# A change to a kernel

A Trainium2 kernel in raw Bass. Each change is traced through the code before it is run; then its result is given, and at the end why.

## The inputs

The reference program's inputs, by name, type and shape:

~~~text
x: float32 [16, 64, 256]
ctx_2048: float32 [16, 64, 256]
L0_xattn_w_in: float32 [192, 64]
L0_xattn_b_in: float32 [192]
L0_xattn_w_out: float32 [64, 64]
L0_xattn_b_out: float32 [64]
L0_xattn_w_ct: float32 [64, 64]
L0_xattn_b_ct: float32 [64]
L0_ffn_gate_w: float32 [8, 256]
L0_ffn_w1: float32 [8, 128, 256]
L0_ffn_w2: float32 [8, 256, 128]
L0_ffn_w3: float32 [8, 128, 256]
L0_ffn_ws1: float32 [128, 256]
L0_ffn_ws2: float32 [256, 128]
L0_ffn_ws3: float32 [128, 256]
~~~

## The kernel

This version passes the check below. Parts that the changes do not touch are left out, as marked.

~~~python
from contextlib import ExitStack
import concourse.bass as bass
from concourse import mybir
F32 = mybir.dt.float32
BF16 = mybir.dt.bfloat16
U32 = mybir.dt.uint32
ALU = mybir.AluOpType
ACT = mybir.ActivationFunctionType
P = 128
B, C, T = 16, 64, 256
PAIRS = B * C // P
HALVES = 4 * PAIRS
H, D = 8, 8
HG = 4
BAND = 64
W = P + BAND
NE, INTER = 8, 128
PARTS = 3
SPAN = PARTS * D
MROW = 96
EPS = 1e-5
NEG = -3.0e38
SLOTS = 5
LOADS = 3
TURNS = 2 * PARTS - 1
LOOP_LO, LOOP_HI = 2, PAIRS - 2
def experts_of(s):
    return [NE] if s == 0 else [2 * s - 2, 2 * s - 1]
class Link:
    def __init__(self, eng, sem):
        self.eng, self.sem, self.base, self.n = eng, sem, 0, 0
    def __call__(self, ins):
        self.n += 1
        ins.then_inc(self.sem, 1)
        return self.n
    def at(self, n=None):
        return self.base + (n or self.n)
    def enter(self, i, per):
        self.start, self.per = self.base + self.n, per
        self.base, self.n = (i - LOOP_LO) * per + self.start, 0
    def leave(self):
        assert self.n == self.per, f"{self.n} links in an iteration"
        self.base, self.n = self.start + (LOOP_HI - LOOP_LO) * self.per, 0
def build(nc, x, ctx_in, w_qk, b_qk, w_v, b_v, w_o, w_ct, b_ct, w_gate, w_1, w_3, w_2, out):
    with ExitStack() as st:
        def sb(name, shape, dt=F32):
            return st.enter_context(nc.sbuf_tensor(name, shape, dt))
        def ps(name, shape):
            return st.enter_context(nc.psum_tensor(name, shape, F32))
        def sem(name):
            return st.enter_context(nc.semaphore(name))
        s_ps = ps("s_ps", [P, 2, 512])
        st_ps = ps("st_ps", [P, 2, 512])
        h_ps = ps("h_ps", [P, 512])
        y_ps = ps("y_ps", [P, 512])
        pv_ps = ps("pv_ps", [P, 512])
        m_ps = ps("m_ps", [P, 512])
        q_dram = nc.dram_tensor("q_parts", (2, PARTS, D * H, T), BF16, kind="Internal").ap()
        k_dram = nc.dram_tensor("k_parts", (2, TURNS, D * H, T), BF16, kind="Internal").ap()
# ... lines 60 to 63 left out
        wo = sb("wo", [P, 2, C])
        wct = sb("wct", [P, P])
        bct = sb("bct", [P, 1])
        gw = sb("gw", [P, 2, NE])
        w1 = sb("w1", [P, 2, (NE + 1) * INTER])
        w3 = sb("w3", [P, 2, (NE + 1) * INTER])
        w2 = sb("w2", [P, NE + 1, T])
# ... lines 71 to 101 left out
        xn2 = sb("xn2", [P, T])
        xn2T = sb("xn2T", [P, 2, P])
        gT = sb("gT", [NE, P])
        gtop, gdif, gexp, gsum, grec = (sb("gtop", [P, 8]), sb("gdif", [P, NE]), sb("gexp", [P, NE]),
                                        sb("gsum", [P, 1]), sb("grec", [P, 1]))
        prob, ptop, pidx, pidf = sb("prob", [P, NE]), sb("ptop", [P, 8]), sb("pidx", [P, 8], U32), sb("pidf", [P, 2])
        pick, comb, combT, crow, cb = (sb("pick", [P, 2, NE]), sb("comb", [P, NE]), sb("combT", [NE, P]),
                                       sb("crow", [1, NE * P]), sb("cb", [P, NE * P]))
        th = sb("th", [P, 2 * P])
        u = sb("u", [P, 2, 2 * P])
        h3 = sb("h3", [P, 2, 2 * P])
        g = sb("g", [P, 2, 2 * P])
        gwt = sb("gwt", [P, 2, 2, P])
        res = sb("res", [P, T])
        NAMES = """x_in ctx_in w_qk_in w_v_in w_o_in w_ct_in w_gate_in w_ffn_in parts_out row_in crow_in out_done
            consts_ready head_ready mrest_ready mid_ready dup_ready x2k_ready zeros_ready ident_ready ks_ready
            ve1_ready rs1_ready xn_ready v_done vnext_ready v_ready qk_done part1_ready rest_ready part2_ready parts_ready
            s_done max_done mparts_ready mt_done mt_ready st_done exp_done band_done pv_done pv_read
            oT_ready o_done y_ready ct_done x2_ready ve2_ready rs2_ready xn2_ready xt_done xt_ready
            gt_done gt_ready g_done gdif_ready gexp_ready comb_ready combt_done combt_ready cb_ready
            up_done tanh_done silu_ready branch_ready hidden_ready gated_ready down_done res_ready
            dve_link pool_link held_sync held_pool held_vector held_tensor held_scalar""".split()
        S = {n: sem(n) for n in NAMES}
        loaded = [sem(f"loaded{j}") for j in range(4)]
        def at(r, value):
            i, low = r
            return value(i) if value(low) > 0 else 0
        def run(eng, body, link=None, per=0):
            for i in range(-1, LOOP_LO):
                body((i, i))
            with eng.Fori(LOOP_LO, LOOP_HI) as i:
                if link:
                    link.enter(i, per)
                body((i, LOOP_LO))
                if link:
                    link.leave()
            for i in range(LOOP_HI, PAIRS + 2):
                body((i, i))
        def has_half(k):
            return 0 <= k < HALVES
        def has_pair(p):
            return 0 <= p < PAIRS
        def buffer_free(o, s):
            return lambda i: SLOTS * (i + o) + {0: 0, 1: -1}.get(s, s - 1)
        block = st.enter_context(nc.Block())
        @block.sync
        def _(sp):
            sp.dma_start(xin[:, :], x[0:P, :]).then_inc(S["x_in"], 16)
            sp.dma_start(wqk[:, :, :], w_qk).then_inc(S["w_qk_in"], 16)
            sp.dma_start(bqk[:, :], b_qk).then_inc(S["w_qk_in"], 16)
            sp.dma_start(wv[:, :], w_v).then_inc(S["w_v_in"], 16)
            sp.dma_start(bv[:, :, :], b_v.to_broadcast([P, 2 * P])).then_inc(S["w_v_in"], 16)
            sp.dma_start(w1[:, :, :], w_1.rearrange("(c p) e -> p c e", p=P)).then_inc(S["w_ffn_in"], 16)
            def later_weights():
                sp.dma_start(wo[:, :, :], w_o).then_inc(S["w_o_in"], 16)
                sp.dma_start(wct[:, :], w_ct).then_inc(S["w_ct_in"], 16)
                sp.dma_start(bct[:, :], b_ct).then_inc(S["w_ct_in"], 16)
                sp.dma_start(gw[:, :, :], w_gate.rearrange("(c p) e -> p c e", p=P)).then_inc(S["w_gate_in"], 16)
                sp.dma_start(w3[:, :, :], w_3.rearrange("(c p) e -> p c e", p=P)).then_inc(S["w_ffn_in"], 16)
            def stacks(i, low, off):
                slot = off % 4
                b, hh = slot // 2, slot % 2
                pair = (i + off // 4, low + off // 4)
                sp.wait_ge(S["st_done"], at((i, low), lambda i: 4 * (4 * i + off - 4 + 1))).then_inc(S["held_sync"], 1)
                sp.wait_ge(S["parts_out"], at(pair, lambda p: 16 * 4 * (p + 1))).then_inc(S["held_sync"], 1)
                if pair[1] == 0:
                    sp.wait_ge(S["zeros_ready"], 2 + slot // 2)
                    sp.wait_ge(S["ks_ready"], 1 + slot // 2)
                for dst, src, turn in ((qs, q_dram, 0), (ks, k_dram, D)):
                    v0 = src[b].rearrange("a (d h) t -> (a d) (h t)", h=H)[0:SPAN, HG * hh * T:HG * (hh + 1) * T]
                    three = bass.AP(tensor=v0.tensor, offset=v0.offset, ap=[[turn * H * T, PARTS], [H * T, SPAN], [1, HG * T]])
                    sp.dma_start(dst[0:PARTS * SPAN, slot, :, :].rearrange("r h t -> r (h t)"), three).then_inc(loaded[slot], 16)
                sp.dma_start(qs[MROW:MROW + PARTS, slot, :, :], zrows[:, :].rearrange("a (h t) -> a h t", h=HG)).then_inc(loaded[slot], 16)
            def body(r):
                i, low = r
                for j in range(4):
                    klow = 4 * low + j
                    if j != 1 and has_half(klow + 3):
                        stacks(i, low, j + 3)
                    if j == 1 and has_pair(low + 2):
                        sp.wait_ge(S["xn_ready"], at(r, lambda i: i + 2)).then_inc(S["held_sync"], 1)
                        sp.dma_start(xin[:, :], x[bass.ds((i + 2) * P, P), :]).then_inc(S["x_in"], 16)
                    if has_half(klow + 1):
                        off = j + 1
                        slot, par = off % 4, off % 2
                        sp.wait_ge(S["mt_ready"], at(r, lambda i: 4 * i + off + 1)).then_inc(S["held_sync"], 1)
                        dst = qs[MROW:MROW + PARTS, slot, :, :].rearrange("a h (q t) -> a (h q) t", q=2)
                        sp.dma_start(dst, mt[:, par, :]).then_inc(S["row_in"], 16)
                    if j == 1 and has_half(klow + 3):
                        stacks(i, low, j + 3)
                    if j == 3 and low == -1:
                        later_weights()
                    if j == 1 and low == 0:
                        sp.dma_start(w2[:, :, :], w_2).then_inc(S["w_ffn_in"], 16)
                    if j == 2 and has_pair(low):
                        sp.wait_ge(S["x2_ready"], at(r, lambda i: i)).then_inc(S["held_sync"], 1)
                        sp.dma_start(ctx[:, :], ctx_in[bass.ds(i * P, P), :]).then_inc(S["ctx_in"], 16)
                        sp.dma_start(xres[:, :], x[bass.ds(i * P, P), :]).then_inc(S["ctx_in"], 16)
                    if j == 0 and has_pair(low + 1):
                        sp.wait_ge(S["parts_ready"], at(r, lambda i: i + 2)).then_inc(S["held_sync"], 1)
                        sp.wait_ge(S["dup_ready"], at(r, lambda i: i + 2)).then_inc(S["held_sync"], 1)
                        sp.wait_ge(loaded[3], at(r, lambda i: 16 * LOADS * (i + 1))).then_inc(S["held_sync"], 1)
                        for b in range(2):
                            for t, (dram, n) in enumerate(((q_dram, PARTS), (k_dram, TURNS))):
                                sp.dma_start(dram[b].rearrange("a r t -> r a t"),
                                             parts[C * b:C * b + C, t, 0:n, :]).then_inc(S["parts_out"], 16)
                    if j == 2 and has_pair(low - 2):
                        sp.wait_ge(S["res_ready"], at(r, lambda i: i - 1)).then_inc(S["held_sync"], 1)
                        sp.dma_start(out[bass.ds((i - 2) * P, P), :], res[:, :]).then_inc(S["out_done"], 16)
                    if j == 3 and has_pair(low - 1):
                        sp.wait_ge(S["combt_ready"], at(r, lambda i: i)).then_inc(S["held_sync"], 1)
                        sp.wait_ge(S["cb_ready"], at(r, lambda i: i - 1)).then_inc(S["held_sync"], 1)
                        sp.dma_start(crow[:, :].rearrange("a (e t) -> a e t", e=NE), combT[:, :]).then_inc(S["crow_in"], 16)
            run(sp, body)
            sp.wait_ge(S["out_done"], 16 * (PAIRS + 1))
        @block.scalar
        def _(act):
            def exp(r, j, n):
                i, low = r
                kt, g0 = n // 2, 2 * (n % 2)
                act.wait_ge(S["st_done"], at(r, lambda i: 4 * (4 * i + j) + n + 1))
                if n == 0:
                    act.wait_ge(S["pv_done"], at(r, lambda i: 4 * i + j - 1))
                act.activation(pt[:, j % 2, kt, g0:g0 + 2, :], st_ps[:, n % 2, 0:2 * W].rearrange("p (h w) -> p h w", h=2),
                               ACT.Exp, scale=float(D) ** -0.5).then_inc(S["exp_done"], 1)
            def max_rows(r, j):
                act.wait_ge(S["mt_done"], at(r, lambda i: 4 * i + j + 2))
                if has_half(4 * r[1] + j):
                    act.wait_ge(S["st_done"], at(r, lambda i: 4 * (4 * i + j) + 2))
                act.wait_ge(S["row_in"], at(r, lambda i: 16 * (4 * i + j)))
                act.copy(mt[:, (j + 1) % 2, :], st_ps[0:PARTS * 2 * HG, 1, 2 * W:]).then_inc(S["mt_ready"], 1)
            def tanh(r, o, s):
                n = len(experts_of(s)) * P
                act.wait_ge(S["up_done"], at(r, lambda i: SLOTS * (i + o) + s + 1))
                act.wait_ge(S["silu_ready"], at(r, lambda i: SLOTS * (i + o) + s))
                act.activation(th[:, 0:n], h_ps[:, 0:n], ACT.Tanh, scale=0.5).then_inc(S["tanh_done"], 1)
                act.wait_ge(S["hidden_ready"], at(r, buffer_free(o, s)))
                act.activation(h3[:, s % 2, 0:n], h_ps[:, 2 * P:2 * P + n], ACT.Identity, scale=0.5).then_inc(S["branch_ready"], 1)
            def body(r):
                i, low = r
                mid, tail, new = has_pair(low - 1), has_pair(low - 2), has_pair(low + 1)
                for j in range(4):
                    here = has_half(4 * low + j)
                    if here:
                        exp(r, j, 0)
                    if j == 0 and new:
                        act.wait_ge(S["qk_done"], at(r, lambda i: i + 2))
                        act.wait_ge(S["parts_out"], at(r, lambda i: 16 * 4 * (i + 1)))
                        for t in range(2):
                            act.activation(parts[:, t, 0, :], m_ps[:, T * t:T * t + T], ACT.Identity,
                                           bias=bqk[:, t:t + 1]).then_inc(S["part1_ready"], 1)
                    if has_half(4 * low + j + 1):
                        max_rows(r, j)
                    if here:
                        exp(r, j, 1)
                    if j == 0 and new:
                        act.wait_ge(S["rest_ready"], at(r, lambda i: i + 2))
                        act.copy(parts[:, :, 1, :], rest[:, :, :]).then_inc(S["part2_ready"], 1)
                    if j == 0 and new:
                        act.wait_ge(S["part2_ready"], at(r, lambda i: i + 2))
                        act.copy(parts[:, 1, PARTS:TURNS, :], parts[:, 1, 0:TURNS - PARTS, :]).then_inc(S["dup_ready"], 1)
                    if j == 0 and has_pair(low):
                        act.wait_ge(S["vnext_ready"], at(r, lambda i: i + 1))
                        act.wait_ge(S["pv_done"], at(r, lambda i: 4 * i))
                        act.copy(v[:, :, :, :, 0:D].rearrange("p a b h d -> p (a b h) d"),
                                 vnext[:, :, :].rearrange("p a (h d) -> p (a h) d", d=D)).then_inc(S["v_ready"], 1)
                    if j == 0 and tail:
                        tanh(r, -2, 3)
                    if j == 1 and tail:
                        tanh(r, -2, 4)
                    if j == 2 and mid:
                        act.wait_ge(S["xt_done"], at(r, lambda i: i))
                        act.wait_ge(S["up_done"], at(r, lambda i: SLOTS * (i - 1)))
                        act.copy(xn2T[:, :, :].rearrange("p c t -> p (c t)"), m_ps[:, 0:2 * P]).then_inc(S["xt_ready"], 1)
                    if here:
                        exp(r, j, 2)
                    if j == 3 and mid:
                        tanh(r, -1, 2)
                    if j == 2 and mid:
                        act.wait_ge(S["gt_done"], at(r, lambda i: i))
                        act.copy(gT[:, :], m_ps[0:NE, 0:P]).then_inc(S["gt_ready"], 1)
                        tanh(r, -1, 0)
                    if here:
                        exp(r, j, 3)
                    if j == 3 and mid:
                        act.wait_ge(S["combt_done"], at(r, lambda i: i))
                        act.wait_ge(S["crow_in"], at(r, lambda i: 16 * (i - 1)))
                        act.copy(combT[:, :], m_ps[0:NE, 0:P]).then_inc(S["combt_ready"], 1)
                    if j == 2 and mid:
                        act.wait_ge(S["x2_ready"], at(r, lambda i: i))
                        act.wait_ge(S["res_ready"], at(r, lambda i: i - 1))
                        act.copy(x2k[:, :], x2[:, :]).then_inc(S["x2k_ready"], 1)
                        act.wait_ge(S["gdif_ready"], at(r, lambda i: i))
                        act.activation(gexp[:, :], gdif[:, :], ACT.Exp, accum_out=gsum[:, :]).then_inc(S["gexp_ready"], 1)
                        tanh(r, -1, 1)
            run(act, body)
        @block.gpsimd
        def _(pool):
# ... lines 300 to 302 left out
            def zero_keys(half):
                two = slice(2 * half, 2 * half + 2)
                link(pool.memset(ks[:, two, :, :].rearrange("p a b c -> p (a b c)").bitcast(U32), 0))
                return lambda: pool.memset(ks[MROW:MROW + PARTS, two, :, :], -1.0).then_inc(S["ks_ready"], 1)
            def constants():
                link(pool.memset(ident[:, :], 0.0))
# ... lines 309 to 320 left out
            def normalize(r, p, n, src, ve, nm, rs, dst, used):
                pool.wait_ge(S[f"ve{n}_ready"], at(r, lambda i: i + p + 1))
                pool.tensor_tensor(rs[:, :], ve[:, :], mhalf[:, :], ALU.pow).then_inc(S[f"rs{n}_ready"], 1)
                pool.wait_ge(S[used], at(r, lambda i: i + p))
                pool.wait_ge(S[f"rs{n}_ready"], at(r, lambda i: i + p + 1)).then_inc(S["held_pool"], 1)
                pool.tensor_scalar(dst[:, :], src[:, :], nm[:, 0:1], rs[:, 0:1], ALU.add,
                                   ALU.mult).then_inc(S["xn_ready" if n == 1 else "xn2_ready"], 1)
            def band_cut(r, j, kt):
                pool.wait_ge(S["exp_done"], at(r, lambda i: 4 * (4 * i + j) + 2 * kt + 2)).then_inc(S["held_pool"], 1)
                edge = BAND * (1 + kt)
                low_side = pt[:, j % 2, kt, :, 0:edge]
                high_side = pt[:, j % 2, kt, :, edge:W]
                pool.affine_select(out=low_side, in_=low_side, compare_op=ALU.is_ge, fill=0.0,
                                   base=BAND - BAND * kt, pattern=[[0, HG], [1, edge]],
                                   channel_multiplier=-1).then_inc(S["band_done"], 1)
                pool.affine_select(out=high_side, in_=high_side, compare_op=ALU.is_ge, fill=0.0,
                                   base=BAND + BAND * kt - edge, pattern=[[0, HG], [-1, W - edge]],
                                   channel_multiplier=1).then_inc(S["band_done"], 1)
            def spread(r, o):
                pool.wait_ge(S["gated_ready"], at(r, lambda i: 4 * (i + o)))
                pool.wait_ge(S["crow_in"], at(r, lambda i: 16 * (i + o + 1))).then_inc(S["held_pool"], 1)
                pool.partition_broadcast(cb[:, :], crow[:, :], P).then_inc(S["cb_ready"], 1)
            def hidden(r, o, s):
                n = len(experts_of(s)) * P
                pool.wait_ge(S["silu_ready"], at(r, lambda i: SLOTS * (i + o) + s + 1))
                pool.wait_ge(S["branch_ready"], at(r, lambda i: SLOTS * (i + o) + s + 1))
                if s == 0:
                    pool.wait_ge(S["down_done"], at(r, lambda i: SLOTS * (i + o)))
                    dst = gwt[:, 0, 0, :]
                else:
                    pool.wait_ge(S["gated_ready"], at(r, lambda i: 4 * (i + o) + max(s - 2, 0)))
                    dst = g[:, s % 2, :]
                pool.tensor_tensor(dst, u[:, s % 2, 0:n], h3[:, s % 2, 0:n], ALU.mult).then_inc(S["hidden_ready"], 1)
            def weigh(r, o, s):
                e0 = experts_of(s)[0]
                if s == 1:
                    pool.wait_ge(S["cb_ready"], at(r, lambda i: i + o + 1))
                pool.wait_ge(S["hidden_ready"], at(r, lambda i: SLOTS * (i + o) + s + 1))
                if s > 1:
                    pool.wait_ge(S["down_done"], at(r, lambda i: SLOTS * (i + o) + s - 1))
                pool.tensor_tensor(gwt[:, s % 2, :, :].rearrange("p e t -> p (e t)"), g[:, s % 2, :],
                                   cb[:, e0 * P:(e0 + 2) * P], ALU.mult).then_inc(S["gated_ready"], 1)
            def body(r):
                i, low = r
                mid, tail = has_pair(low - 1), has_pair(low - 2)
                for j in range(4):
                    here = has_half(4 * low + j)
                    if j == 0 and low == -1:
                        minus = zero_keys(0)
                        normalize(r, 1, 1, xin, ve1, nm1, rs1, xn, "v_done")
                        constants()
                        pool.wait_ge(S["ident_ready"], 2)
                        minus()
                        pool.wait_ge(S["ks_ready"], 1)
                    if j == 0 and tail:
                        weigh(r, -2, 1)
                    if j == 1 and tail:
                        hidden(r, -2, 3)
                        weigh(r, -2, 3)
                    if j == 3 and mid:
                        hidden(r, -1, 1)
                    if here:
                        band_cut(r, j, 0)
                    if j == 0 and has_pair(low + 1):
                        pool.wait_ge(S["parts_out"], at(r, lambda i: 16 * 4 * (i + 1)))
                        pool.wait_ge(S["part2_ready"], at(r, lambda i: i + 2))
                        pool.tensor_tensor(parts[:, :, 2, :], rest[:, :, :], parts[:, :, 1, :],
                                           ALU.subtract).then_inc(S["parts_ready"], 1)
                    if j == 0 and low == -1:
                        minus = zero_keys(1)
                        pool.wait_ge(S["pool_link"], link.at())
                        minus()
                        pool.wait_ge(S["ks_ready"], 2)
                    if j == 0 and tail:
                        weigh(r, -2, 2)
                    if j == 1 and mid:
                        normalize(r, -1, 2, x2, ve2, nm2, rs2, xn2, "xt_done")
                    if j == 1 and tail:
                        hidden(r, -2, 4)
                        weigh(r, -2, 4)
                    if j == 2 and mid:
                        hidden(r, -1, 0)
                    if j == 3 and mid:
                        hidden(r, -1, 2)
                    if j == 2 and has_pair(low + 2):
                        normalize(r, 2, 1, xin, ve1, nm1, rs1, xn, "v_done")
                    if here:
                        band_cut(r, j, 1)
                    if j == 3 and mid:
                        spread(r, -1)
            run(pool, body)
        @block.vector
        def _(dve):
# ... lines 414 to 416 left out
            def zero_queries(half):
                two = slice(2 * half, 2 * half + 2)
                dve.memset(qs[:, two, :, :].rearrange("p a b c -> p (a b c)").bitcast(U32), 0).then_inc(S["zeros_ready"], 1)
            def norm_stats(src, stat, mv, ve, nm, ready):
                link(dve.bn_stats(stat[:, :], src[:, :]))
                dve.wait_ge(S["dve_link"], link.at()).then_inc(S["held_vector"], 1)
                link(dve.bn_aggr(mv[:, :], stat[:, :]))
                dve.wait_ge(S["dve_link"], link.at())
                dve.tensor_scalar(nm[:, :], mv[:, 0:1], -1.0, None, ALU.mult)
                dve.tensor_scalar(ve[:, :], mv[:, 1:2], EPS, None, ALU.add).then_inc(S[ready], 1)
            def row_max(r, j, n):
                qt = n // 2
                dve.wait_ge(S["s_done"], at(r, lambda i: 4 * (4 * i + j + 2) + n + 1)).then_inc(S["held_vector"], 1)
                for hd in range(2):
                    col = 2 * (2 * (n % 2) + hd) + qt
                    ins = dve.tensor_tensor_reduce(masked[:, 2 * n + hd, :], s_ps[:, n % 2, W * hd:W * hd + W], band[:, qt, :], 1.0, NEG,
                                                   ALU.add, ALU.max, mx[:, j % 2, col:col + 1])
                ins.then_inc(S["max_done"], 1)
            def max_head(r, j):
                dve.wait_ge(S["mt_done"], at(r, lambda i: 4 * i + j + 1))
                dve.wait_ge(S["max_done"], at(r, lambda i: 4 * (4 * i + j + 3)))
                dve.tensor_copy(mparts[:, j % 2, 0, :], mx[:, j % 2, :]).then_inc(S["head_ready"], 1)
            def max_part(r, j, step):
# ... lines 440 to 450 left out
            def divide_turn(r, b, p):
                dve.wait_ge(S["pv_done"], at(r, lambda i: 4 * (i + p) + 2 * b + 2))
                dve.transpose(o1[:, :, :].rearrange("p a b -> p (a b)"), pv_ps[:, :]).then_inc(S["pv_read"], 1)
            def divide_recip(r, b, p):
                dve.wait_ge(S["pv_read"], at(r, lambda i: 2 * (i + p) + b + 1))
                link(dve.reciprocal(rden[:, :], o1[:, :, D]))
            def divide(r, b, p):
                link(dve.tensor_tensor(o2[:, :, 0:D], o1[:, :, 0:D], rden[:, :].unsqueeze(2).to_broadcast([P, 16, D]), ALU.mult))
            def divide_back(r, b, p):
                dve.wait_ge(S["o_done"], at(r, lambda i: i + p))
                dve.transpose(oT[:, b, :], o2[:, :, :].rearrange("p a b -> p (a b)")).then_inc(S["oT_ready"], 1)
            def silu(r, o, s):
                n = len(experts_of(s)) * P
                dve.wait_ge(S["branch_ready"], at(r, lambda i: SLOTS * (i + o) + s + 1))
                dve.wait_ge(S["hidden_ready"], at(r, buffer_free(o, s)))
                dve.scalar_tensor_tensor(out=u[:, s % 2, 0:n], in0=th[:, 0:n], scalar=1.0, in1=h_ps[:, 0:n],
                                         op0=ALU.add, op1=ALU.mult).then_inc(S["silu_ready"], 1)
            def first_rest(r):
                dve.wait_ge(S["part1_ready"], at(r, lambda i: 2 * (i + 2)))
                dve.wait_ge(S["parts_ready"], at(r, lambda i: i + 1))
                for t in range(2):
                    ins = dve.scalar_tensor_tensor(out=rest[:, t, :], in0=m_ps[:, T * t:T * t + T],
                                                   scalar=bqk[:, t:t + 1], in1=parts[:, t, 0, :],
                                                   op0=ALU.add, op1=ALU.subtract)
                ins.then_inc(S["rest_ready"], 1)
            def next_v(r):
                if r[1] == -1:
                    dve.wait_ge(S["w_v_in"], 32)
                dve.wait_ge(S["v_done"], at(r, lambda i: i + 2))
                dve.wait_ge(S["v_ready"], at(r, lambda i: i + 1))
                dve.tensor_tensor(vnext[:, :, :].rearrange("p a d -> p (a d)"), m_ps[:, 0:2 * P],
                                  bv[:, :, :].rearrange("p a d -> p (a d)"), ALU.add).then_inc(S["vnext_ready"], 1)
            def gate(r):
                dve.wait_ge(S["ctx_in"], at(r, lambda i: 32 * i))
                dve.wait_ge(S["ct_done"], at(r, lambda i: i - 1))
                dve.wait_ge(S["o_done"], at(r, lambda i: i))
                dve.scalar_tensor_tensor(out=y[:, :], in0=m_ps[:, 0:T], scalar=0.0, in1=ctx[:, :],
                                         op0=ALU.max, op1=ALU.mult).then_inc(S["y_ready"], 1)
            def residual(r):
                if r[1] == 1:
                    dve.wait_ge(S["w_ct_in"], 32)
                dve.wait_ge(S["x2k_ready"], at(r, lambda i: i - 1))
                dve.wait_ge(S["xn2_ready"], at(r, lambda i: i - 1))
                dve.wait_ge(S["ct_done"], at(r, lambda i: i))
                dve.scalar_tensor_tensor(out=x2[:, :], in0=m_ps[:, 0:T], scalar=bct[:, 0:1], in1=xres[:, :],
                                         op0=ALU.add, op1=ALU.add).then_inc(S["x2_ready"], 1)
                dve.wait_ge(S["x2_ready"], at(r, lambda i: i))
                norm_stats(x2, stat2, mv2, ve2, nm2, "ve2_ready")
            def result(r):
                dve.wait_ge(S["x2k_ready"], at(r, lambda i: i - 1))
                dve.wait_ge(S["out_done"], at(r, lambda i: 16 * (i - 1)))
                dve.wait_ge(S["down_done"], at(r, lambda i: SLOTS * (i - 1)))
                dve.tensor_tensor(res[:, :], y_ps[:, 0:T], x2k[:, :], ALU.add).then_inc(S["res_ready"], 1)
            def body(r):
                i, low = r
                mid, tail, new = has_pair(low - 1), has_pair(low - 2), has_pair(low + 1)
                for j in range(4):
                    ahead = has_half(4 * low + j + 2)
# ... lines 509 to 517 left out
                        dve.memset(o2[:, :, :], 1.0).then_inc(S["consts_ready"], 1)
                        for e in range(NE):
                            dve.memset(iota8[:, e:e + 1], float(e)).then_inc(S["consts_ready"], 1)
                        dve.wait_ge(S["w_qk_in"], 32)
                    if j == 0 and ahead:
                        row_max(r, j, 1)
                    if j == 0 and new:
                        first_rest(r)
                    if j == 3 and mid:
                        dve.wait_ge(S["gexp_ready"], at(r, lambda i: i))
                        link(dve.reciprocal(grec[:, :], gsum[:, :]))
                        rec_at = link.n
                        silu(r, -1, 1)
                    if j == 0 and ends:
                        divide_turn(r, b, p)
                    if j == 3 and mid:
                        dve.wait_ge(S["dve_link"], link.at(rec_at))
                        link(dve.tensor_scalar(prob[:, :], gexp[:, :], grec[:, 0:1], None, ALU.mult))
                        prob_at = link.n
                    if j != 0 and ahead:
                        row_max(r, j, 1)
                    if j == 3 and mid:
                        dve.wait_ge(S["dve_link"], link.at(prob_at)).then_inc(S["held_vector"], 1)
                        link(dve.max(ptop[:, :], prob[:, :]))
                        top_at = link.n
# ... lines 543 to 561 left out
                    if j == 3 and mid:
                        dve.wait_ge(S["dve_link"], link.at(float_at))
                        for n in range(2):
                            link(dve.tensor_scalar(pick[:, n, :], iota8[:, :], pidf[:, n:n + 1], ptop[:, n:n + 1],
                                                   ALU.is_equal, ALU.mult))
                        pick_at = link.n
                    if ahead:
                        row_max(r, j, 3)
                    if j == 3 and mid:
                        dve.wait_ge(S["dve_link"], link.at(pick_at))
                        dve.wait_ge(S["combt_done"], at(r, lambda i: i - 1))
                        dve.tensor_tensor(comb[:, :], pick[:, 0, :], pick[:, 1, :], ALU.add).then_inc(S["comb_ready"], 1)
                    if j == 1 and mid:
                        residual(r)
                    if ahead:
                        max_head(r, j)
                    if ahead:
                        max_part(r, j, 0)
                    if ends:
                        dve.wait_ge(S["dve_link"], link.at(divided))
                        divide_back(r, b, p)
                    if ahead:
                        max_part(r, j, 1)
                    if ahead:
                        max_part(r, j, 2)
                    if j == 0 and tail:
                        silu(r, -2, 3)
                    if j == 2 and mid:
                        silu(r, -1, 0)
                    if j == 2 and has_pair(low):
                        divide_turn(r, 0, 0)
# ... lines 593 to 599 left out
                    if j == 0 and low == -1:
                        zero_queries(1)
                        dve.wait_ge(S["ident_ready"], 2)
                    if j == 1 and tail:
                        silu(r, -2, 4)
                    if j == 2 and tail:
                        result(r)
                    if j == 2 and mid:
# ... lines 608 to 612 left out
                    if j == 3 and mid:
                        silu(r, -1, 2)
            run(dve, body, link, DVE_LINKS)
        @block.tensor
        def _(pe):
            def scores(r, j, n):
                slot, qt, g0 = (j + 2) % 4, n // 2, 2 * (n % 2)
                if n == 0:
                    pe.wait_ge(loaded[slot], at(r, lambda i: 16 * LOADS * (i + (j + 2) // 4 + 1)))
                pe.wait_ge(S["max_done"], at(r, lambda i: 4 * (4 * i + j + 2) + n - 1))
                for hd in range(2):
                    ins = pe.matmul(s_ps[:, n % 2, W * hd:W * hd + W], qs[:, slot, g0 + hd, P * qt:P * qt + P],
                                    ks[:, slot, g0 + hd, BAND * qt:BAND * qt + W], start=True, stop=True)
                ins.then_inc(S["s_done"], 1)
            def scores_t(r, j, n):
                kt, g0 = n // 2, 2 * (n % 2)
                if n == 0:
                    pe.wait_ge(S["row_in"], at(r, lambda i: 16 * (4 * i + j + 1)))
                pe.wait_ge(S["exp_done"], at(r, lambda i: 4 * (4 * i + j) + n - 1))
                if n == 3 and has_half(4 * r[1] + j + 1):
                    pe.wait_ge(S["mt_ready"], at(r, lambda i: 4 * i + j + 2))
                for hd in range(2):
                    ins = pe.matmul(st_ps[:, n % 2, W * hd:W * hd + W], ks[:, j, g0 + hd, P * kt:P * kt + P],
                                    qs[:, j, g0 + hd, BAND * kt:BAND * kt + W], start=True, stop=True)
                ins.then_inc(S["st_done"], 1)
            def turn_max(r, j):
                pe.wait_ge(S["exp_done"], at(r, lambda i: 4 * (4 * i + j)))
                pe.wait_ge(S["mt_ready"], at(r, lambda i: 4 * i + j + 1))
                if r[1] == -1:
                    pe.wait_ge(S["ident_ready"], 2)
                pe.wait_ge(S["mparts_ready"], at(r, lambda i: 4 * i + j + 2))
                pe.matmul(st_ps[0:PARTS * 2 * HG, 1, 2 * W:], mparts[:, (j + 1) % 2, :, :].rearrange("p a b -> p (a b)"), identb[:, :],
                          start=True, stop=True).then_inc(S["mt_done"], 1)
            def probs_v(r, j, kt):
# ... lines 647 to 649 left out
                if kt == 0:
                    pe.wait_ge(S["v_ready"], at(r, lambda i: i + (j + 3) // 4))
                    if hh == 0:
                        pe.wait_ge(S["pv_read"], at(r, lambda i: (4 * i + j - 1) // 2 if isinstance(i, int) else 2 * i + (j - 1) // 2))
                for gq in range(HG):
                    ins = pe.matmul(pv_ps[32 * gq:32 * gq + 32, T * hh + BAND * kt:T * hh + BAND * kt + W],
                                    v[:, kt, b, HG * hh + gq, :], pt[:, (j - 1) % 2, kt, gq, :],
                                    start=(kt == 0), stop=(kt == 1), skip_group_check=True)
                if kt == 1:
                    ins.then_inc(S["pv_done"], 1)
            def up(r, o, s):
                es = experts_of(s)
                pe.wait_ge(S["silu_ready"], at(r, lambda i: SLOTS * (i + o) + s))
                pe.wait_ge(S["branch_ready"], at(r, lambda i: SLOTS * (i + o) + s))
                if s == 0:
                    pe.wait_ge(S["xt_ready"], at(r, lambda i: i + o + 1))
                    if r[1] + o == 0:
                        pe.wait_ge(S["w_ffn_in"], 48)
                for t, w in enumerate((w1, w3)):
                    for n, e in enumerate(es):
                        c0 = (2 * t + n) * P
                        for c in range(2):
                            ins = pe.matmul(h_ps[:, c0:c0 + P], w[:, c, e * INTER:(e + 1) * INTER], xn2T[:, c, :],
                                            start=(c == 0), stop=(c == 1))
                ins.then_inc(S["up_done"], 1)
            def down(r, o, s):
                es = experts_of(s)
                if s == 0:
                    pe.wait_ge(S["hidden_ready"], at(r, lambda i: SLOTS * (i + o) + 1))
                    pe.wait_ge(S["res_ready"], at(r, lambda i: i + o))
                else:
                    pe.wait_ge(S["gated_ready"], at(r, lambda i: 4 * (i + o) + s))
                for n, e in enumerate(es):
                    ins = pe.matmul(y_ps[:, 0:T], gwt[:, s % 2, n, :], w2[:, e, :],
                                    start=(s == 0), stop=(s == SLOTS - 1 and n == 1))
                ins.then_inc(S["down_done"], 1)
            def qk(r):
                pe.wait_ge(S["combt_ready"], at(r, lambda i: i - 1))
                if r[1] == -1:
                    pe.wait_ge(S["w_qk_in"], 32)
                pe.wait_ge(S["xn_ready"], at(r, lambda i: i + 2))
                for t in range(2):
                    ins = pe.matmul(m_ps[:, T * t:T * t + T], wqk[:, t, :], xn[:, :], start=True, stop=True)
                ins.then_inc(S["qk_done"], 1)
            def project_v(r):
                pe.wait_ge(S["part1_ready"], at(r, lambda i: 2 * (i + 2)))
                pe.wait_ge(S["rest_ready"], at(r, lambda i: i + 2))
                if r[1] == -1:
                    pe.wait_ge(S["w_v_in"], 32)
                for kt in range(2):
                    ins = pe.matmul(m_ps[:, P * kt:P * kt + P], xn[:, P * kt:P * kt + P], wv[:, :], start=True, stop=True)
                ins.then_inc(S["v_done"], 1)
            def project_o(r):
                pe.wait_ge(S["vnext_ready"], at(r, lambda i: min(i + 2, PAIRS) if isinstance(i, int) else i + 2))
                if r[1] == 1:
                    pe.wait_ge(S["w_o_in"], 16)
                pe.wait_ge(S["oT_ready"], at(r, lambda i: 2 * i))
                for b in range(2):
                    for hh in range(2):
                        ins = pe.matmul(m_ps[C * b:C * b + C, 0:T], wo[:, hh, :], oT[:, b, T * hh:T * hh + T],
                                        start=(hh == 0), stop=(hh == 1))
                ins.then_inc(S["o_done"], 1)
            def project_ct(r):
                if r[1] == 1:
                    pe.wait_ge(S["w_ct_in"], 32)
                pe.wait_ge(S["y_ready"], at(r, lambda i: i))
                pe.matmul(m_ps[:, 0:T], wct[:, :], y[:, :], start=True, stop=True).then_inc(S["ct_done"], 1)
            def turn_x(r):
                pe.wait_ge(S["x2_ready"], at(r, lambda i: i))
                pe.wait_ge(S["xn2_ready"], at(r, lambda i: i))
                for c in range(2):
                    ins = pe.transpose(m_ps[:, P * c:P * c + P], xn2[:, P * c:P * c + P], ident[:, :])
                ins.then_inc(S["xt_done"], 1)
            def logits(r):
                if r[1] == 1:
                    pe.wait_ge(S["w_gate_in"], 16)
                pe.wait_ge(S["xt_ready"], at(r, lambda i: i))
                for c in range(2):
                    ins = pe.matmul(m_ps[0:NE, 0:P], gw[:, c, :], xn2T[:, c, :], start=(c == 0), stop=(c == 1))
                ins.then_inc(S["gt_done"], 1)
            def turn_logits(r):
                pe.wait_ge(S["gt_ready"], at(r, lambda i: i)).then_inc(S["held_tensor"], 1)
                pe.transpose(m_ps[:, 0:NE], gT[:, :], ident[0:NE, 0:NE]).then_inc(S["g_done"], 1)
            def turn_comb(r):
                pe.wait_ge(S["gdif_ready"], at(r, lambda i: i))
                pe.wait_ge(S["comb_ready"], at(r, lambda i: i))
                pe.transpose(m_ps[0:NE, 0:P], comb[:, :], ident[:, :]).then_inc(S["combt_done"], 1)
            def body(r):
                i, low = r
                mid, tail, new = has_pair(low - 1), has_pair(low - 2), has_pair(low + 1)
                for j in range(4):
                    here, ahead, rows, back = (has_half(4 * low + j + d) for d in (0, 2, 1, -1))
                    def s(n):
                        if ahead:
                            scores(r, j, n)
                    def t(n):
                        if n == 1 and rows:
                            turn_max(r, j)
                        if here:
                            scores_t(r, j, n)
                    def pv(*kts):
                        if back:
                            for kt in kts:
                                probs_v(r, j, kt)
                    t(0)
                    s(0)
                    if j == 0:
                        if new:
                            qk(r)
                        s(1)
                        t(1)
                        s(2)
                        pv(0, 1)
                        s(3)
                        if tail:
                            up(r, -2, 3)
                        t(2)
                        t(3)
                        if new:
                            project_v(r)
                        if tail:
                            down(r, -2, 1)
                    if j == 1:
                        s(1)
                        t(1)
                        s(2)
                        if mid:
                            project_o(r)
                        pv(0, 1)
                        s(3)
                        if mid:
                            project_ct(r)
                        if tail:
                            down(r, -2, 2)
                            up(r, -2, 4)
                        t(2)
                        t(3)
                        if tail:
                            down(r, -2, 3)
                    if j == 2:
                        s(1)
                        t(1)
                        s(2)
                        if mid:
                            turn_x(r)
                        t(2)
                        s(3)
                        if mid:
                            logits(r)
                            up(r, -1, 0)
                        pv(0, 1)
                        if tail:
                            down(r, -2, 4)
                        if mid:
                            turn_logits(r)
                        t(3)
                        if mid:
                            up(r, -1, 1)
                    if j == 3:
                        if mid:
                            down(r, -1, 0)
                        s(1)
                        t(1)
# ... lines 813 to 816 left out
                        if mid:
                            up(r, -1, 2)
                        t(3)
                        if mid:
                            turn_comb(r)
            run(pe, body)
DVE_LINKS = 16
_IN = ["x", "ctx_in", "w_qk", "b_qk", "w_v", "b_v", "w_o", "w_ct", "b_ct", "w_gate", "w_1", "w_3", "w_2"]
def kernel(x, ctx_2048, L0_xattn_w_in, L0_xattn_b_in, L0_xattn_w_out, L0_xattn_b_out, L0_xattn_w_ct, L0_xattn_b_ct,
# ... lines 826 to 831 left out
    def twice(m):
        z = np.zeros_like(m)
        return np.block([[m, z], [z, m]])
    q_k = w_in[:2 * C].reshape(2, H, D, C).transpose(0, 3, 2, 1).reshape(2, C, C)
    b_qk = b_in[:2 * C].reshape(2, H, D).transpose(2, 1, 0).reshape(C, 2)
    w_o = np.zeros((HG, 32, 2, C), w_in.dtype)
    w_o[:, :D] = a["L0_xattn_w_out"].T.reshape(2, HG, D, C).transpose(1, 2, 0, 3)
    w_o[0, D, 0] = a["L0_xattn_b_out"]
    ins = {
        "x": a["x"].reshape(B * C, T), "ctx_in": a["ctx_2048"].reshape(B * C, T),
        "w_qk": np.stack([twice(q_k[0]), twice(q_k[1])], axis=1), "b_qk": np.concatenate([b_qk, b_qk]),
        "w_v": twice(w_in[2 * C:].T), "b_v": np.tile(b_in[2 * C:], 4).reshape(1, 2 * P),
        "w_o": w_o.reshape(P, 2, C),
        "w_ct": twice(a["L0_xattn_w_ct"]), "b_ct": np.tile(a["L0_xattn_b_ct"], 2).reshape(P, 1),
        "w_gate": a["L0_ffn_gate_w"].T,
        "w_1": np.concatenate([a["L0_ffn_w1"].transpose(2, 0, 1).reshape(T, NE * INTER), a["L0_ffn_ws1"].T], axis=1),
        "w_3": np.concatenate([a["L0_ffn_w3"].transpose(2, 0, 1).reshape(T, NE * INTER), a["L0_ffn_ws3"].T], axis=1),
        "w_2": np.concatenate([a["L0_ffn_w2"].transpose(2, 0, 1), a["L0_ffn_ws2"].T[:, None]], axis=1),
    }
    nc = bacc.Bacc("TRN2", target_bir_lowering=False, num_devices=1)
    arrays, args = {}, []
    for name in _IN:
        t = np.ascontiguousarray(ins[name])
        arrays[f"in_{name}"] = t
        args.append(nc.dram_tensor(f"in_{name}", t.shape, mybir.dt.from_np(t.dtype), kind="ExternalInput").ap())
    args.append(nc.dram_tensor("out_0", (B * C, T), F32, kind="ExternalOutput").ap())
# ... lines 858 to 861 left out
~~~

## The check

Each version is built for the chip and then run in the instruction-level simulator with its race detector on. The run must end, and the outputs must be finite and agree with the reference within bounds. A version can fail by a data race, a semaphore race, a deadlock, NaN or inf, wrong values, a read of memory that it has not written, or a refusal by the build. The simulator fills memory that was never written with NaN and refuses most reads of bytes that still belong to an earlier tile.

## Change 1, to the kernel above

~~~diff
--- before.py
+++ after.py
@@ -141,6 +141,8 @@
             return 0 <= k < HALVES
         def has_pair(p):
             return 0 <= p < PAIRS
+        def h_bank(r, o, s):
+            return s_ps[:, 0, :] if r[1] + o == PAIRS - 1 and s % 2 else h_ps[:, :]
         def buffer_free(o, s):
             return lambda i: SLOTS * (i + o) + {0: 0, 1: -1}.get(s, s - 1)
         block = st.enter_context(nc.Block())
@@ -152,12 +154,11 @@
             sp.dma_start(wv[:, :], w_v).then_inc(S["w_v_in"], 16)
             sp.dma_start(bv[:, :, :], b_v.to_broadcast([P, 2 * P])).then_inc(S["w_v_in"], 16)
             sp.dma_start(w1[:, :, :], w_1.rearrange("(c p) e -> p c e", p=P)).then_inc(S["w_ffn_in"], 16)
-            def later_weights():
-                sp.dma_start(wo[:, :, :], w_o).then_inc(S["w_o_in"], 16)
-                sp.dma_start(wct[:, :], w_ct).then_inc(S["w_ct_in"], 16)
-                sp.dma_start(bct[:, :], b_ct).then_inc(S["w_ct_in"], 16)
-                sp.dma_start(gw[:, :, :], w_gate.rearrange("(c p) e -> p c e", p=P)).then_inc(S["w_gate_in"], 16)
-                sp.dma_start(w3[:, :, :], w_3.rearrange("(c p) e -> p c e", p=P)).then_inc(S["w_ffn_in"], 16)
+            sp.dma_start(wo[:, :, :], w_o).then_inc(S["w_o_in"], 16)
+            sp.dma_start(wct[:, :], w_ct).then_inc(S["w_ct_in"], 16)
+            sp.dma_start(bct[:, :], b_ct).then_inc(S["w_ct_in"], 16)
+            sp.dma_start(gw[:, :, :], w_gate.rearrange("(c p) e -> p c e", p=P)).then_inc(S["w_gate_in"], 16)
+            sp.dma_start(w3[:, :, :], w_3.rearrange("(c p) e -> p c e", p=P)).then_inc(S["w_ffn_in"], 16)
             def stacks(i, low, off):
                 slot = off % 4
                 b, hh = slot // 2, slot % 2
@@ -189,10 +190,9 @@
                         sp.dma_start(dst, mt[:, par, :]).then_inc(S["row_in"], 16)
                     if j == 1 and has_half(klow + 3):
                         stacks(i, low, j + 3)
-                    if j == 3 and low == -1:
-                        later_weights()
-                    if j == 1 and low == 0:
-                        sp.dma_start(w2[:, :, :], w_2).then_inc(S["w_ffn_in"], 16)
+                    if j < 3 and low == 0:
+                        third = slice(3 * j, 3 * j + 3)
+                        sp.dma_start(w2[:, third, :], w_2[:, third, :]).then_inc(S["w_ffn_in"], 16)
                     if j == 2 and has_pair(low):
                         sp.wait_ge(S["x2_ready"], at(r, lambda i: i)).then_inc(S["held_sync"], 1)
                         sp.dma_start(ctx[:, :], ctx_in[bass.ds(i * P, P), :]).then_inc(S["ctx_in"], 16)
@@ -234,9 +234,10 @@
                 n = len(experts_of(s)) * P
                 act.wait_ge(S["up_done"], at(r, lambda i: SLOTS * (i + o) + s + 1))
                 act.wait_ge(S["silu_ready"], at(r, lambda i: SLOTS * (i + o) + s))
-                act.activation(th[:, 0:n], h_ps[:, 0:n], ACT.Tanh, scale=0.5).then_inc(S["tanh_done"], 1)
+                h = h_bank(r, o, s)
+                act.activation(th[:, 0:n], h[:, 0:n], ACT.Tanh, scale=0.5).then_inc(S["tanh_done"], 1)
                 act.wait_ge(S["hidden_ready"], at(r, buffer_free(o, s)))
-                act.activation(h3[:, s % 2, 0:n], h_ps[:, 2 * P:2 * P + n], ACT.Identity, scale=0.5).then_inc(S["branch_ready"], 1)
+                act.activation(h3[:, s % 2, 0:n], h[:, 2 * P:2 * P + n], ACT.Identity, scale=0.5).then_inc(S["branch_ready"], 1)
             def body(r):
                 i, low = r
                 mid, tail, new = has_pair(low - 1), has_pair(low - 2), has_pair(low + 1)
@@ -463,7 +464,7 @@
                 n = len(experts_of(s)) * P
                 dve.wait_ge(S["branch_ready"], at(r, lambda i: SLOTS * (i + o) + s + 1))
                 dve.wait_ge(S["hidden_ready"], at(r, buffer_free(o, s)))
-                dve.scalar_tensor_tensor(out=u[:, s % 2, 0:n], in0=th[:, 0:n], scalar=1.0, in1=h_ps[:, 0:n],
+                dve.scalar_tensor_tensor(out=u[:, s % 2, 0:n], in0=th[:, 0:n], scalar=1.0, in1=h_bank(r, o, s)[:, 0:n],
                                          op0=ALU.add, op1=ALU.mult).then_inc(S["silu_ready"], 1)
             def first_rest(r):
                 dve.wait_ge(S["part1_ready"], at(r, lambda i: 2 * (i + 2)))
@@ -527,7 +528,8 @@
                         dve.wait_ge(S["gexp_ready"], at(r, lambda i: i))
                         link(dve.reciprocal(grec[:, :], gsum[:, :]))
                         rec_at = link.n
-                        silu(r, -1, 1)
+                        if low != PAIRS:
+                            silu(r, -1, 1)
                     if j == 0 and ends:
                         divide_turn(r, b, p)
                     if j == 3 and mid:
@@ -571,6 +573,8 @@
                         dve.wait_ge(S["dve_link"], link.at(pick_at))
                         dve.wait_ge(S["combt_done"], at(r, lambda i: i - 1))
                         dve.tensor_tensor(comb[:, :], pick[:, 0, :], pick[:, 1, :], ALU.add).then_inc(S["comb_ready"], 1)
+                        if low == PAIRS:
+                            silu(r, -1, 1)
                     if j == 1 and mid:
                         residual(r)
                     if ahead:
@@ -659,17 +663,23 @@
                     ins.then_inc(S["pv_done"], 1)
             def up(r, o, s):
                 es = experts_of(s)
-                pe.wait_ge(S["silu_ready"], at(r, lambda i: SLOTS * (i + o) + s))
-                pe.wait_ge(S["branch_ready"], at(r, lambda i: SLOTS * (i + o) + s))
+                h = h_bank(r, o, s)
+                if r[1] + o == PAIRS - 1 and s > 0:
+                    pe.wait_ge(S["max_done"], 4 * HALVES)
+                    pe.wait_ge(S["silu_ready"], at(r, lambda i: SLOTS * (i + o) + s - 1))
+                    pe.wait_ge(S["branch_ready"], at(r, lambda i: SLOTS * (i + o) + s - 1))
+                else:
+                    pe.wait_ge(S["silu_ready"], at(r, lambda i: SLOTS * (i + o) + s))
+                    pe.wait_ge(S["branch_ready"], at(r, lambda i: SLOTS * (i + o) + s))
                 if s == 0:
                     pe.wait_ge(S["xt_ready"], at(r, lambda i: i + o + 1))
                     if r[1] + o == 0:
-                        pe.wait_ge(S["w_ffn_in"], 48)
+                        pe.wait_ge(S["w_ffn_in"], 16 * 5)
                 for t, w in enumerate((w1, w3)):
                     for n, e in enumerate(es):
                         c0 = (2 * t + n) * P
                         for c in range(2):
-                            ins = pe.matmul(h_ps[:, c0:c0 + P], w[:, c, e * INTER:(e + 1) * INTER], xn2T[:, c, :],
+                            ins = pe.matmul(h[:, c0:c0 + P], w[:, c, e * INTER:(e + 1) * INTER], xn2T[:, c, :],
                                             start=(c == 0), stop=(c == 1))
                 ins.then_inc(S["up_done"], 1)
             def down(r, o, s):
@@ -703,6 +713,8 @@
                 pe.wait_ge(S["vnext_ready"], at(r, lambda i: min(i + 2, PAIRS) if isinstance(i, int) else i + 2))
                 if r[1] == 1:
                     pe.wait_ge(S["w_o_in"], 16)
+                if r[1] == PAIRS:
+                    pe.wait_ge(S["combt_ready"], PAIRS - 1)
                 pe.wait_ge(S["oT_ready"], at(r, lambda i: 2 * i))
                 for b in range(2):
                     for hh in range(2):
@@ -737,6 +749,7 @@
             def body(r):
                 i, low = r
                 mid, tail, new = has_pair(low - 1), has_pair(low - 2), has_pair(low + 1)
+                last, final = low == PAIRS, low == PAIRS + 1
                 for j in range(4):
                     here, ahead, rows, back = (has_half(4 * low + j + d) for d in (0, 2, 1, -1))
                     def s(n):
@@ -767,7 +780,9 @@
                         t(3)
                         if new:
                             project_v(r)
-                        if tail:
+                        if final:
+                            up(r, -2, 4)
+                        if tail and not last:
                             down(r, -2, 1)
                     if j == 1:
                         s(1)
@@ -779,12 +794,15 @@
                         s(3)
                         if mid:
                             project_ct(r)
+                        if last:
+                            down(r, -2, 1)
                         if tail:
                             down(r, -2, 2)
+                        if tail and not final:
                             up(r, -2, 4)
                         t(2)
                         t(3)
-                        if tail:
+                        if tail and not last:
                             down(r, -2, 3)
                     if j == 2:
                         s(1)
@@ -792,6 +810,8 @@
                         s(2)
                         if mid:
                             turn_x(r)
+                        if last:
+                            down(r, -2, 3)
                         t(2)
                         s(3)
                         if mid:
~~~

### Trace

1. The hunks, in order.
   - `h_bank` selects `s_ps` bank 0 for odd slots of pair 7, and `h_ps` otherwise.
   - The wo, wct, bct, gw and w3 loads move to the head of SP.
   - w2 becomes three loads at low = 0, j = 0..2.
   - `tanh` and `silu` read through `h_bank`.
   - At low = 8, `silu(r, -1, 1)` moves behind the `comb` add.
   - `up` gets new waits for pair 7 and writes through `h_bank`. The `w_ffn_in` target becomes 80.
   - `project_o` gains a `combt_ready` wait at low = 8.
   - On PE, `down(6,1)` and `down(6,3)` move later at low = 8, and `up(7,4)` moves earlier at low = 9.

2. Which trips are affected? PAIRS = 8 and HALVES = 32. The peeled trips are -1, 0, 1, the loop covers 2..5, and 6..9 follow. In the loop `low` is 2, so `r[1] + o` is 1 or 0 and never 7, and `low == PAIRS` is false. The new bank is therefore used only for pair 7: slot 1 at low = 8 and slot 3 at low = 9. No register-valued index meets it, and `DVE_LINKS` is unaffected because `silu` makes no link.

3. Weights. `w_ffn_in` is raised by w1, w3 and three thirds of w2, which makes 5 × 16 = 80. The sole wait asks for 80, the full total, so no partial count can satisfy it. The slices 0:3, 3:6 and 6:9 cover all NE + 1 = 9 experts. Can SP reach the last third before PE needs it? It is issued at low = 0, j = 2. SP first passes `stacks(…,5)`, with `st_done` 8, and `mt_ready` 4, both met by halves 1 and 3. The first `up` is at low = 1, j = 2, so there is no cycle. The moved loads write weight tiles that no printed earlier line touches, and the waits on `w_o_in`, `w_ct_in` and `w_gate_in` keep their totals.

4. Is `s_ps` bank 0 free when `up(7,1)` writes it at low = 8? Score matmuls need `ahead`, which ends at low = 7, j = 1 (half 31). `row_max` increments `max_done` four times per half, 128 in all, and `up` waits for `4 * HALVES` = 128. That covers all DVE reads of the bank. Earlier writes were PE's own matmuls. The bank is 512 fp32 wide and `c0` ends at 512, so the shape fits. `silu` has `th` in SBUF and one PSUM tensor input, which is legal: the Trainium skill allows VectorE at most one tensor input from PSUM.

5. Relaxed `up` waits, by slot of pair 7 (base 35).
   - Slot 0 waits for 35/35 and writes `h_ps`; all of pair 6 has been read.
   - Slot 1 waits for 35 and writes the other bank while slot 0 may still be read.
   - Slot 2 waits for 36/36, so slot 0's silu and branch reads of `h_ps` are complete.
   - Slot 3 waits for 37/37, so slot 1's reads of `s_ps` are complete.
   - Slot 4 waits for 38/38, so slot 2's reads are complete.

   The tanh read precedes the branch on ACT's strict FIFO, and silu waits for the branch. Is the single `th` still safe with two slots in flight? `tanh` still waits for `silu_ready` 35 + s, so the previous silu has read it. `h3` and `u` keep their `buffer_free` waits. `up_done` rises in slot order, because PE still issues ups 0 to 4.

6. The moved `silu(7,1)`: can `comb` depend on it? `comb` needs gexp (ACT issues it before `tanh(-1,1)`), DVE links and `combt_done` 7. None needs silu 37. Then silu 37 frees `tanh(7,2)`, which waits for `up_done` 38. Besides `max_done` 128, PE's `up(7,2)` needs only silu and branch 36, and slot 0 gives these at j = 2. `turn_comb` follows and ACT copies `combT`. Pool's `hidden(7,1)` waits for silu 37, `hidden(7,2)` for 38, and then `spread` runs. `silu(7,2)` needs `hidden_ready` 36, from slot 0. The chain is acyclic.

7. Low = 8, `down(6,1)` now after `project_ct`. The earlier position carried an ordering: `gated_ready` 25 implied `cb_ready`, `crow_in` and thus `combt_ready` 7, so ACT had read `m_ps` before `project_o` wrote it. With no `qk` at low = 8, does anything replace it? `pe.wait_ge(S["combt_ready"], PAIRS - 1)` does, with value 7, which is pair 6's copy. At low = 7 `last` is false, so `down(5,1)` stays at j = 0 and carries that order still.

8. Does `project_ct` depend on `down(6,1)`? It needs `y_ready` 8, from `gate`, which needs `o_done` 8, `ct_done` 7 and `ctx_in` 256. The DMA for the last is issued by SP at low = 7. On DVE, silu slot 3 of pair 6 needs `hidden_ready` 32 and `branch_ready` 34, which need no new down. Pool's `weigh(6,3)` waits for `down_done` 32, that is `down(6,1)`, and sits before `normalize` for `xn2`. PE reaches `down(6,1)` without `xn2`, so Pool proceeds. The placement of `gate` and `ends` is left out; the moved lines add no dependency to them.

9. `down(6,2)` needs `gated_ready` 26. `weigh(6,2)` needs `down_done` 31, which is slot 0 at low = 7. `up(6,4)` follows as before. `turn_x` waits for `x2_ready` 8 and `xn2_ready` 8. Pool's normalize comes after `weigh(6,3)` and needs `ve2_ready` from `residual`, which needs `ct_done` 8, already issued. Then `down(6,3)` needs gated 27, which was produced before that normalize. `weigh(6,4)` needs `down_done` 33, which is `down(6,2)`. `down(6,4)` needs gated 28. The count order 1, 2, 3, 4 is intact, so `down_done` still means the same slots. `turn_x` overtaking `down(6,3)` exposes nothing: `x2_ready` proves that `residual` has read `m_ps`.

10. Low = 9, PE j = 0: `up(7,3)`, `up(7,4)`, then `down(7,1)`. `up(7,4)` needs silu 38, from DVE's last act of low = 8, which needs branch 38 and hidden 36. Neither needs `down(7,1)`. Pool's `weigh(7,2)` needs `down_done` 36, from low = 8, and `weigh(7,3)` needs 37, from `down(7,1)`. Slots 2, 3 and 4 then go down in order, and `result` waits for 40. Each runs exactly once: `tail and not last` holds at 9, and `tail and not final` drops only the old `up(7,4)`.

11. `y_ps`: `down(7,0)` still waits for `res_ready` 7. At low = 8, `result` follows `silu(7,0)` on DVE. That silu needs branch 36, hence `up(7,0)`, which precedes `down(6,4)` on PE and does not wait for it. `result` then gets `down_done` 35. This closes without a cycle.

12. Weighing. The riskiest new access is the write of `s_ps` bank 0 by `up(7,1)` and `up(7,3)`. It is closed by `pe.wait_ge(S["max_done"], 4 * HALVES)` and by the silu and branch waits at `s - 1`. The lost order on `m_ps` is restored by the `combt_ready` wait. Left-out lines in body and probs_v stay a residual doubt. The forecast is a pass.

Verdict before the run: it passes the check (chance of passing: 88 in 100).

### Result

The version passed the check.

## Why change 1 passed

A near version failed with a data race:

~~~text
PsumBankConflict: PSUM bank conflict (core 0): PE WRITE(m_ps) and the earlier Activation READ(m_ps) both use PSUM bank 7, partitions 0-31, and nothing orders them: the earlier instruction is Activation instruction #301 and engine PE is only synchronized with Activation instructions through #300.
Prior Instruction I-915 : ACT TensorCopy wait:S[crow_in]>=96 out=[dt.float32@combT_set:[[128, 8], [1, 128]]] in=[dt.float32@m_ps_set:[[512, 8], [1, 128]]]  update:S[combt_ready]++1
[cut]
~~~

From that version to this one:

~~~diff
--- before.py
+++ after.py
@@ -714,4 +714,6 @@
                 if r[1] == 1:
                     pe.wait_ge(S["w_o_in"], 16)
+                if r[1] == PAIRS:
+                    pe.wait_ge(S["combt_ready"], PAIRS - 1)
                 pe.wait_ge(S["oT_ready"], at(r, lambda i: 2 * i))
                 for b in range(2):
~~~

The weakest place is PSUM tile `m_ps` at low = 8. Before the change, PE ran `down(r, -2, 1)` at j = 0 there, and its wait for `gated_ready` 25 carried an order nobody wrote down. `weigh(6,1)` waits for `cb_ready` 7, `spread` for `crow_in` 112, and SP's load of `crow` for `combt_ready` 7. So ACT's copy of `m_ps` into `combT` for pair 6 was over before `project_o` wrote `m_ps`. `qk`, which waits on `combt_ready` itself, last runs at low = 6.

The change issues that `down` after `project_o` and `project_ct`, so the chain is gone at that point. The added `pe.wait_ge(S["combt_ready"], PAIRS - 1)` replaces it: 7 is exactly pair 6's copy.

The near version differs only by that wait. Its message names the pair: a PE write of `m_ps` against I-915, the ACT copy from `m_ps_set` that waits for `crow_in` 96 = 16 * (7 - 1), so trip 7, pair 6. PE was synchronized only through Activation #300; the copy is #301.

The deciding rule, that unordered accesses of two engines to one bank and quadrant conflict, is in the message and in the Trainium skill's page on PSUM. The other new risk, `s_ps` bank 0, is closed by `max_done` 128 and the waits at `s - 1`.

On a chip. No chip run of this version is shown, and a pass in the simulator leaves that open.

The trace in hindsight. The forecast was right. Step 7 decided it: it found that moving `down(6,1)` removes the order between ACT's read of `m_ps` and `project_o`, and it named the wait that restores it, with value 7. The near version's run confirms that very pair.

Recounted: `w_ffn_in` 80, `max_done` 128, base 35, `down_done` 31, 32, 33, 36, 37 and 40.

Step 4's four `row_max` calls per half rest partly on left-out DVE lines, and step 8 leaves the placement of `gate` open; the pass settles both for the simulator.

To carry over. When a block is issued later on an engine, list what its wait implied through other engines, and check that every shared PSUM bank written before its new place still has that order, by a wait of its own or through another carrier, above all in peeled trips where a carrier such as `qk` no longer runs.
